# A change to a kernel

A Trainium2 kernel in raw Bass. Each change is traced through the code before it is run; then its result is given, and at the end why.

## The inputs

From the reference program:

~~~python
kernel_name = 'mk_macaron_d2_jaxref_r8_cb9c9f'
~~~

The reference program's inputs, by name, type and shape:

~~~text
L0_attn_hidden_states: float32 [1, 1024, 512]
L0_attn_in_proj_w: float32 [18560, 512]
L0_attn_conv_w: float32 [10240, 1, 4]
L0_attn_conv_b: float32 [10240]
L0_attn_dt_bias: float32 [128]
L0_attn_D: float32 [128]
L0_attn_norm_w: float32 [8192]
L0_attn_out_proj_w: float32 [512, 8192]
L0_ffn_kernel: bool [512, 512]
L0_ffn_scale: float32 []
L1_attn_Wq: float32 [512, 512]
L1_attn_Wk: float32 [128, 512]
L1_attn_Wv: float32 [128, 512]
L1_attn_Wo: float32 [512, 512]
L1_ffn_k0: bool [512, 512]
L1_ffn_s0: float32 []
L1_ffn_k1: bool [512, 512]
L1_ffn_s1: float32 []
L1_ffn_k2: bool [512, 512]
L1_ffn_s2: float32 []
~~~

## The kernel

This version passes the check below. Parts that the changes do not touch are left out, as marked.

~~~python
import math
from contextlib import ExitStack
import numpy as np
import concourse.bass as bass
from concourse import mybir
F32 = mybir.dt.float32
BF16 = mybir.dt.bfloat16
U8 = mybir.dt.uint8
I32 = mybir.dt.int32
ALU = mybir.AluOpType
ACT = mybir.ActivationFunctionType
AX = mybir.AxisListType
P = 128
S = 1024
D = 512
NT = S // P
KT = D // P
BANK = 512
EPS = 1e-5
NH = 128
HD = 64
NS = 128
NG = 8
HG = NH // NG
INTER = NH * HD
GW = INTER // NG
XT = GW // P
CT = XT + 2
CONV_DIM = INTER + 2 * NG * NS
TAPS = 4
NU = 2 * NT
HU = HG // 2
DT_MIN, DT_MAX = 0.001, 100.0
AH = 32
# ... lines 35 to 67 left out
def layer_norm(nc, env, X, hT, stack):
    with ExitStack() as ctx:
        sb = lambda n, s, t: ctx.enter_context(nc.sbuf_tensor(f"{stack}_{n}", s, t))
        sem = lambda n: ctx.enter_context(nc.semaphore(f"{stack}_{n}"))
# ... lines 72 to 79 left out
        with nc.Block() as block:
            @block.vector
            def _(dve):
# ... lines 83 to 88 left out
                dve.tensor_scalar(var_eps[:], mean_var[:, :, 1], EPS, None, ALU.add).then_inc(var_done, 1)
                dve.wait_ge(rstd_done, 1)
                for t in range(NT):
                    if t >= 2:
                        dve.wait_ge(turned_done, t - 1)
                    dve.tensor_scalar(normed[:, t % 2, :], X[:, t, :], mean_var[:, t, 0:1], rstd[:, t:t + 1],
                                      ALU.subtract, ALU.mult).then_inc(normed_done, 1)
# ... lines 96 to 109 left out
            def _(act):
                for t in range(NT):
                    act.wait_ge(turned_done, t + 1)
                    act.activation(hT[:, :, t * P:(t + 1) * P], turned[t % 2][:], ACT.Copy).then_inc(hT_done, 1)
        clear(nc, (stats_done, aggr_done, var_done, rstd_done, normed_done, turned_done, hT_done))
def ffn_one(nc, env, X, hT, kernel_u8, scale, stack):
    with ExitStack() as ctx:
        sb = lambda n, s, t: ctx.enter_context(nc.sbuf_tensor(f"{stack}_{n}", s, t))
        sem = lambda n: kept_semaphore(env, ctx.enter_context(nc.semaphore(f"{stack}_{n}")))
# ... lines 119 to 131 left out
        def _(dve):
# ... lines 133 to 139 left out
            for t in range(NT):
                dve.wait_ge(product_done, t + 1)
                dve.scalar_tensor_tensor(out=X[:, t, :], in0=product[t % 2][:], scalar=half_scale[:, 0:1],
                                         in1=X[:, t, :], op0=ALU.mult, op1=ALU.add).then_inc(added, 1)
        @block.tensor
        def _(pe):
            pe.wait_ge(weight_done, KT)
            for t in range(NT):
                if t >= 2:
                    pe.wait_ge(added, t - 1)
                for k in range(KT):
                    last = pe.matmul(product[t % 2][:], hT[:, k, t * P:(t + 1) * P], weight[:, k, :],
                                     start=(k == 0), stop=(k == KT - 1))
                last.then_inc(product_done, 1)
def ffn_three(nc, env, X, hT, kernels_u8, scales, stack):
    NL = 3
    HALVES = S // BANK
    with ExitStack() as ctx:
        sb = lambda n, s, t: ctx.enter_context(nc.sbuf_tensor(f"{stack}_{n}", s, t))
        sem = lambda n: kept_semaphore(env, ctx.enter_context(nc.semaphore(f"{stack}_{n}")))
# ... lines 160 to 175 left out
        def _(dve):
# ... lines 177 to 180 left out
            for n in range(NL):
                for k in range(KT):
                    if n == 0:
                        dve.tensor_scalar(weight[:, n, k, :], bits[:, n, k, :], 2.0, -1.0, ALU.mult,
                                          ALU.add).then_inc(weight_done, 1)
                    else:
                        dve.tensor_scalar(weight[:, n, k, :], bits[:, n, k, :], env.factor2[:, k:k + 1],
                                          env.minus_factor[:, k:k + 1], ALU.mult, ALU.add).then_inc(weight_done, 1)
            for t in range(NT):
                dve.wait_ge(product_done, NHID + t + 1)
                dve.scalar_tensor_tensor(out=X[:, t, :], in0=product[t % 4][:], scalar=scale[:, 2:3],
                                         in1=X[:, t, :], op0=ALU.mult, op1=ALU.add).then_inc(added, 1)
        @block.tensor
        def _(pe):
            n_product = 0
            for n in range(2):
                src = hT if n == 0 else hidden[:, 0]
# ... lines 198 to 235 left out
def mamba(nc, env, X, hT):
    CONV, GATE = "conv", "gate"
    PAIRS = ((CONV, XT), (CONV, 0), (GATE, 0), (CONV, 2), (GATE, 2), (CONV, 4), (GATE, 4), (CONV, 6), (GATE, 6))
    NP = len(PAIRS)
    LAST_CONV = NP - 2
# ... lines 241 to 246 left out
    UG = NU
    TOTAL = NG * NU
    with ExitStack() as ctx:
# ... lines 250 to 255 left out
        cs = sb("cs", [P, NT, NH])
# ... lines 257 to 264 left out
        gate = sb("gate", [P, XT, S])
        b_tok = sb("b_tok", [P, NT, NS])
        cb = sb("cb", [P, NT, P])
        mix = sb("mix", [P, 3, HU, P])
# ... lines 269 to 273 left out
        t_sums = sb("t_sums", [P, 3, KH, BANK])
        state = sb("state", [P, 2, BANK])
        squares_mem = sb("squares", [P, XT * P])
        square_all = env.spare
        ms, rstd = env.spare8
        ps_x = ctx.enter_context(nc.psum_tensor("m_ps_x", [P, 2, BANK], F32))
        ps_y = ctx.enter_context(nc.psum_tensor("m_ps_y", [P, 2, BANK], F32))
        ps_c = ctx.enter_context(nc.psum_tensor("m_ps_c", [P, 2, BANK], F32))
        ps_d = ctx.enter_context(nc.psum_tensor("m_ps_d", [P, 2, BANK], F32))
        ps_xT, ps_ssq = [ps_y[:, 0], ps_y[:, 1]], ps_x[:, 0, 0:1]
        ps_off, ps_diag = ps_c[:, 0], ps_c[:, 1]
        ps_state, ps_out = ps_d[:, 0], [ps_x[:, 1], ps_d[:, 1]]
        squares = squares_mem[:, 0:4 * P].rearrange("p (i l) -> p i l", i=4)
# ... lines 287 to 293 stand in the diff
        s_sums = lambda p: s_first if p == 0 else s_odd if p % 2 else s_even
        h_lo, h_hi = hT[:, 0:KH], hT[:, KH:KT]
        b_11, b_21, b_22 = h_lo[:, :, 0:BANK], h_hi[:, :, 0:BANK], h_hi[:, :, BANK:S]
        t_1, t_2, t_3, t_4 = h_lo[:, :, BANK:S], t_sums[:, 0], t_sums[:, 1], t_sums[:, 2]
        by_chunk = lambda ps: ps[:].rearrange("p a (c h) -> p (a c) h", h=P)
        dt_in, params_in, out_w_in = sem("dt_in"), sem("params_in"), sem("out_w_in")
        proj_w_in = [sem(f"proj_w_in{i}") for i in range(RING)]
        rows_out, mix_in, fade_in = sem("rows_out"), [sem(f"mix_in{i}") for i in range(3)], [sem("fade_in0"), sem("fade_in1")]
        dt_prod, dt_step, dt_acted, da_done, sums_done, sums_read = (
            sem("dt_prod"), sem("dt_step"), sem("dt_acted"), sem("da_done"), sem("sums_done"), sem("sums_read"))
        t_done, s_done, prod_done, p1_kept, u_done, c_done, raw_kept, first_tap, tap_step, conv_done, xbc_done = (
            sem("t_done"), sem("s_done"), sem("prod_done"), sem("p1_kept"), sem("u_done"), sem("c_done"), sem("raw_kept"), sem("first_tap"), sem("tap_step"), sem("conv_done"), sem("xbc_done"))
        gate_done, w_scaled = sem("gate_done"), sem("w_scaled")
        b_turned, b_done, cb_prod, cb_done = sem("b_turned"), sem("b_done"), sem("cb_prod"), sem("cb_done")
# ... lines 308 to 317 left out
        c_at = lambda g, p: 3 * (g * NP + p)
        u_at = lambda g, p: 2 * (g * NP + p)
        prod_at = lambda g, p: 7 * (g * NP + p)
        off_at = lambda g, u: g * LATE + u - 1
        state_at = lambda g, u: g * LATE + u + 1
        faded_at = lambda g, u: g * (LATE - 2) + u - 1
        step_at = lambda g, u: g * (5 * LATE + 2 * 4) + (4 * u if u < 2 else 8 + 5 * (u - 2))
        read_at = lambda U: step_at(U // NU, U % NU)
        program = ctx.enter_context(ExitStack())
        block = program.enter_context(nc.Block())
        dt_w = xdt[:].rearrange("p a b c d -> p (a b c d)")[:, 0:KT * NH].rearrange("p (k h) -> p k h", k=KT)
        dt_bias = mix[:].rearrange("p a h l -> p (a h l)")[:, 0:NH]
        da = gate[:].rearrange("p a b -> p (a b)")[:, 4 * NT * NH:5 * NT * NH].rearrange("p (c h) -> p c h", c=NT)
# ... lines 331 to 337 stand in the diff
        def by_pair(a, c, g, half):
            return a[:, c, g * HG + half * HU:g * HG + (half + 1) * HU].rearrange("p (x i) -> p i x", x=2) \
                .unsqueeze(3).to_broadcast([P, 4, 2, HD])
# ... lines 341 to 347 stand in the diff
            return one[:, 0:BANK], one[:, BANK:S], two[:, 0:BANK], two[:, BANK:S]
        def scaled_x(slot):
            return xdt[:, slot]
        def by_two(a):
            return a.rearrange("p (i x d) -> p i x d", i=4, x=2)
        @block.sync
        def _(sp):
            sp.dma_start(dt_w, env.dram["dt_w"].rearrange("(k p) h -> p k h", p=P)).then_inc(dt_in, 16)
            sp.dma_start(dt_bias, env.dram["dt_bias"].partition_broadcast(P)).then_inc(dt_in, 16)
            for n in range(RING):
                sp.dma_start(w_proj[:, n], env.dram["w_proj"][0, n]).then_inc(proj_w_in[n], 16)
            sp.dma_start(conv_p[:], env.dram["conv_p"]).then_inc(params_in, 16)
            sp.dma_start(norm_w[:], env.dram["norm_w"]).then_inc(params_in, 16)
            sp.dma_start(d_col[:], env.dram["d_col"]).then_inc(params_in, 16)
            sp.dma_start(w_out[:], env.dram["w_out"][0]).then_inc(out_w_in, 16)
            sp.wait_ge(sums_read, 5)
            for q in range(2 * NG):
                rows = slice(q * NT, (q + 1) * NT)
                heads = slice(q * HU, (q + 1) * HU)
                sp.dma_start(env.cs_rows[rows].rearrange("c (h l) -> h c l", h=HU), cs_T[heads]).then_inc(rows_out, 16)
                sp.dma_start(env.fade_rows[rows].rearrange("c (h l) -> h c l", h=HU), fade_T[heads]).then_inc(rows_out, 16)
            sp.wait_ge(rows_out, 16 * 4 * NG)
            for g in range(NG):
                for u in range(NU):
                    c, half = u // 2, u % 2
                    U = g * UG + u
# ... lines 374 to 382 stand in the diff
                        if U >= 2:
                            sp.wait_ge(y_step, read_at(U - 1))
                        for x in range(2):
                            sp.dma_start(fade[x * HD:(x + 1) * HD, u % 2],
                                         env.fade_rows[row, x * BANK:(x + 1) * BANK].partition_broadcast(HD)).then_inc(
                                             fade_in[u % 2], 16)
        @block.tensor
        def _(pe):
            def strassen(g, p):
                n = g * NP + p
                a, b, c, d = banks[p % 2]
                w = w_proj[:, n % RING]
                a_11, a_12, a_22 = w[:, 0:KH, 0:P], w[:, KH:KT, 0:P], w[:, KH:KT, P:2 * P]
                s_1, s_2, s_3, s_4 = (s_sums(p)[:, i] for i in range(4))
                def product(out, weights, tokens, start, stop):
                    for k in range(KH):
                        last = pe.matmul(out, weights[:, k, :], tokens[:, k, :], start=start and k == 0,
# ... lines 400 to 408 stand in the diff
                    pe.wait_ge(ms_done, g * NT)
                    pe.wait_ge(added, g * NT)
                    pe.wait_ge(state_done, g * LATE)
                elif p >= 2:
                    pe.wait_ge(raw_kept if PAIRS[p - 2][0] == CONV else gate_done, done_11(g, p - 2))
                    pe.wait_ge(u_done, u_at(g, p - 2) + 1)
                product(a, a_11, b_11, True, False)
                if p == 0 and g:
# ... lines 417 to 428 stand in the diff
                if p == NP - 1:
                    turn_b(g)
                    b_times_c(g)
                pe.wait_ge(u_done, u_at(g, p) + 2)
                product(c, a_22, t_4, False, True)
                pe.wait_ge(c_done, c_at(g, p) + 1)
                product(d, s_4, b_22, False, True)
            def turn_b(g):
                pe.wait_ge(xbc_done, g * CT + 1)
                pe.wait_ge(raw_kept, done_11(g, LAST_CONV))
                pe.wait_ge(u_done, u_at(g, LAST_CONV) + 1)
                for c in range(NT):
                    last = pe.transpose(ps_x[:, c // 4, (c % 4) * P:(c % 4 + 1) * P],
                                        xbc[:, XT, c * P:(c + 1) * P], env.ident[:])
                last.then_inc(b_turned, 1)
            def b_times_c(g):
                pe.wait_ge(xbc_done, g * CT + 2)
                pe.wait_ge(c_done, c_at(g, LAST_CONV) + 3)
                for c in range(NT):
                    last = pe.matmul(ps_d[:, c // 4, (c % 4) * P:(c % 4 + 1) * P], xbc[:, XT, c * P:(c + 1) * P],
                                     xbc[:, XT + 1, c * P:(c + 1) * P], start=True, stop=True)
                last.then_inc(cb_prod, 1)
            def turn_x(g, u):
                c, half = u // 2, u % 2
                pe.wait_ge(xbc_done, g * CT + 2 + 4 * half + 4)
                if u >= 2:
                    pe.wait_ge(x_read, g * UG + u - 1)
                elif u:
                    pe.wait_ge(u_done, u_at(g, NP - 1) + 1)
                else:
                    pe.wait_ge(gate_done, done_11(g, NP - 1))
# ... lines 460 to 462 left out
            def products(g, u):
                c, half = u // 2, u % 2
                U = g * UG + u
                if u == 0:
                    pe.wait_ge(c_done, c_at(g, NP - 1) + 3)
                    pe.wait_ge(b_done, g + 1)
                else:
                    pe.wait_ge(y_step, read_at(U))
# ... lines 471 to 476 left out
                pe.wait_ge(mix_done, U + 1)
                pe.wait_ge(x_read, U + 1)
                for i in range(4):
                    for x in range(2):
                        last = pe.matmul(ps_diag[x * HD:(x + 1) * HD, i * P:(i + 1) * P], xdt[:, u % 2, i, x, :],
                                         mix[:, u % 3, 4 * x + i, :], start=True, stop=True)
                last.then_inc(y_prod, 1)
                if c < NT - 1:
# ... lines 485 to 487 left out
                    else:
                        pe.wait_ge(cb_done, g + 1)
                    pe.matmul(ps_state, b_tok[:, c, :], xdec[:], start=True, stop=True).then_inc(state_prod, 1)
# ... lines 491 to 497 left out
            def output(g, u):
                c, half = u // 2, u % 2
                pe.wait_ge(y_done, g * UG + u + 1)
                if u == 0:
                    pe.wait_ge(w_scaled, (g + 1) * XT)
                    pe.wait_ge(cb_done, g + 1)
                if half == 0 and c >= 2:
                    pe.wait_ge(added, g * NT + c - 1)
                elif u == 0:
                    pe.wait_ge(b_done, g + 1)
                for i in range(4):
                    last = pe.matmul(ps_out[c % 2], gate[:, half * 4 + i, c * P:(c + 1) * P], w_out[:, half * 4 + i, :],
                                     start=(half == 0 and i == 0), stop=(half == 1 and i == 3))
                last.then_inc(out_prod, 1)
            pe.wait_ge(dt_in, 32)
            for c in range(NT):
                for k in range(KT):
                    last = pe.matmul(by_chunk(ps_c)[:, c, :], hT[:, k, c * P:(c + 1) * P], dt_w[:, k, :],
                                     start=(k == 0), stop=(k == KT - 1))
            last.then_inc(dt_prod, 1)
            for g in range(NG):
                for p in range(NP):
                    strassen(g, p)
                    if g == 0 and p == 3:
                        pe.wait_ge(da_done, 1)
                        pe.wait_ge(c_done, c_at(0, 3) + 3)
                        for ps, mask in ((ps_c, env.upto), (ps_d, env.after)):
                            for c in range(NT):
                                last = pe.matmul(by_chunk(ps)[:, c, :], mask[:], da[:, c], start=True, stop=True)
                            last.then_inc(sums_done, 1)
                        pe.wait_ge(sums_read, 1)
                        for c in range(NT):
                            last = pe.matmul(by_chunk(ps_c)[:, c, :], env.ones[:], da[:, c], start=True, stop=True)
                        last.then_inc(sums_done, 1)
                        pe.wait_ge(sums_read, 2)
                        for c in range(NT):
                            last = pe.matmul(by_chunk(ps_d)[:, c, :], da[:, c], env.upto[:], start=True, stop=True)
# ... lines 535 to 548 left out
        def _(pool):
            def weight_sums(g, p):
                n = g * NP + p
# ... lines 552 to 555 left out
                elif p == 0 and g:
                    pool.wait_ge(mix_done, g * UG)
                elif p == 1:
                    if g:
                        pool.wait_ge(y_prod, g * UG)
                        pool.wait_ge(dec_done, g * LATE)
                    else:
                        pool.wait_ge(dt_prod, 1)
                elif p == 2 and g:
                    pool.wait_ge(sq_done, g * UG)
                    pool.wait_ge(sq_summed, g * UG)
                pool.wait_ge(proj_w_in[n % RING], 16 * (n // RING + 1))
                pool.tensor_tensor(out[:, 0], a_21, a_22, ALU.add).then_inc(s_done, 1)
                pool.wait_ge(s_done, 4 * n + 1)
                pool.tensor_tensor(out[:, 1], out[:, 0], a_11, ALU.subtract).then_inc(s_done, 1)
                pool.tensor_tensor(out[:, 2], a_11, a_21, ALU.subtract).then_inc(s_done, 1)
                pool.wait_ge(s_done, 4 * n + 3)
                pool.tensor_tensor(out[:, 3], a_12, out[:, 1], ALU.subtract).then_inc(s_done, 1)
            weight_sums(0, 0)
            for g in range(NG):
                def decayed(u):
                    c, half = u // 2, u % 2
                    if c < NT - 1:
                        pool.wait_ge(x_read, g * UG + u + 1)
# ... lines 580 to 583 left out
                for p in range(1, NP):
# ... lines 585 to 590 left out
                for u in range(NU):
                    c, half = u // 2, u % 2
                    U = g * UG + u
# ... lines 594 to 604 left out
                    pool.wait_ge(sq_done, U + 1)
                    if U:
                        pool.wait_ge(sq_summed, U)
                    pool.tensor_tensor(square_two[:], squares[:, 0:2], squares[:, 2:4], ALU.add).then_inc(sq_step, 1)
                    pool.wait_ge(sq_step, U + 1)
                    if U >= 2:
                        pool.wait_ge(chunk_summed, U // 2)
                    pool.tensor_tensor(square_sum[:, half], square_two[:, 0], square_two[:, 1], ALU.add).then_inc(sq_summed, 1)
                    if half:
                        pool.wait_ge(sq_summed, U + 1)
                        pool.wait_ge(ssq_prod, g * NT + c)
                        pool.tensor_tensor(square_all[:], square_sum[:, 0], square_sum[:, 1], ALU.add).then_inc(chunk_summed, 1)
# ... lines 617 to 619 left out
        def _(act):
            def keep_p1(g, p):
# ... lines 622 to 624 left out
                if p == 0 and g:
                    act.wait_ge(out_prod, g * UG - 1)
                    act.wait_ge(sq_done, g * UG - 1)
                elif p == 1 and g:
                    act.wait_ge(y_prod, g * UG)
                elif kind == CONV and p >= 3:
                    act.wait_ge(conv_done, g * CT + convs_before(p))
                elif kind == GATE and j == 2:
                    act.wait_ge(conv_done, g * CT + 2)
                elif kind == GATE and j == 0 and g:
                    act.wait_ge(out_prod, g * UG)
                    act.wait_ge(sq_done, g * UG)
                elif kind == GATE and g == 0 and j == 4:
                    act.wait_ge(sums_done, 4)
                elif kind == GATE and g == 0 and j == 6:
# ... lines 640 to 644 left out
            def tap(g, p, n):
# ... lines 646 to 652 left out
                elif g and i == 1:
                    act.wait_ge(off_done, g * LATE)
                elif g and i == 2:
                    act.wait_ge(y_step, read_at(g * UG))
# ... lines 657 to 666 left out
            def open_rest(g, p):
                one_hi, two = halves(p)[1], gate[:, PAIRS[p][1] + 1]
# ... lines 669 to 672 left out
            def next_load(n):
                if RING <= n < NG * NP:
                    act.dma_start(w_proj[:, n % RING], env.dram["w_proj"][n // NP, n % NP]).then_inc(proj_w_in[n % RING], 16)
            def decays(g, u):
                c, half = u // 2, u % 2
                U = g * UG + u
                act.wait_ge(mix_in[u % 3], 16 * (g * (6 if u % 3 == 0 else 5) + u // 3 + 1))
                h0 = g * HG + half * HU
                for h in range(HU):
                    act.activation(mix[:, u % 3, h, :], mix[:, u % 3, h, :], ACT.Relu, bias=cs[:, c, h0 + h:h0 + h + 1],
                                   scale=-1.0).then_inc(lag_done, 1)
                act.wait_ge(lag_done, HU * (U + 1))
                act.activation(mix[:, u % 3], mix[:, u % 3], ACT.Exp, scale=-1.0).then_inc(exp_done, 1)
            def square(g, u):
                c, half = u // 2, u % 2
                U = g * UG + u
                act.wait_ge(y_done, U + 1)
                if U:
                    act.wait_ge(sq_step, U)
                act.activation(squares, gated(c, half), ACT.Square, scale=float(GW) ** -0.5).then_inc(sq_done, 1)
            def scale_weights(g, tiles):
# ... lines 694 to 699 stand in the diff
            act.activation(u_, e, ACT.Exp, scale=-1.0).then_inc(dt_acted, 1)
            act.wait_ge(dt_step, 2)
            act.activation(ln, e, ACT.Ln).then_inc(dt_acted, 1)
            act.wait_ge(params_in, 48)
            for g in range(NG):
# ... lines 705 to 710 stand in the diff
                    if PAIRS[p][0] == CONV:
# ... lines 712 to 717 stand in the diff
                        act.wait_ge(b_turned, g + 1)
                        act.activation(b_tok[:], by_chunk(ps_x), ACT.Copy).then_inc(b_done, 1)
                    if PAIRS[p][0] == CONV:
                        tap(g, p, 0)
                        tap(g, p, 1)
                    else:
                        open_rest(g, p)
                    if p == 2 and g:
                        act.dma_start(w_out[:], env.dram["w_out"][g]).then_inc(out_w_in, 16)
                    if g == 0 and p == 3:
                        act.wait_ge(sums_done, 1)
                        act.activation(cs[:], by_chunk(ps_c), ACT.Copy).then_inc(sums_read, 1)
                        act.wait_ge(sums_done, 2)
                        act.activation(decay_out[:], by_chunk(ps_d), ACT.Exp).then_inc(sums_read, 1)
                        act.wait_ge(sums_done, 3)
                        act.activation(decay_chunk[:], by_chunk(ps_c), ACT.Exp).then_inc(sums_read, 1)
# ... lines 734 to 744 stand in the diff
                    square(g, u)
        @block.vector
        def _(dve):
            def middle_sums(g, p):
                one_lo, one_hi, two_lo, two_hi = halves(p)
                a, b, c, d = banks[p % 2]
                dve.wait_ge(prod_done, prod_at(g, p) + 2)
                dve.wait_ge(p1_kept, g * NP + p + 1)
                dve.tensor_tensor(one_hi, b, two_lo, ALU.add).then_inc(u_done, 1)
                dve.wait_ge(prod_done, prod_at(g, p) + 3)
                dve.wait_ge(u_done, u_at(g, p) + 1)
                dve.tensor_tensor(two_hi, c, one_hi, ALU.add).then_inc(u_done, 1)
                dve.wait_ge(prod_done, prod_at(g, p) + 4)
                dve.wait_ge(u_done, u_at(g, p) + 2)
                dve.tensor_tensor(two_hi, d, two_hi, ALU.add).then_inc(c_done, 1)
            def last_sums(g, p):
# ... lines 761 to 763 left out
                dve.tensor_tensor(two_lo, c, one_hi, ALU.add).then_inc(c_done, 1)
                dve.wait_ge(prod_done, prod_at(g, p) + 7)
                dve.wait_ge(c_done, c_at(g, p) + 2)
                dve.tensor_tensor(one_hi, d, one_hi, ALU.add).then_inc(c_done, 1)
            def convolve(g, p, half):
                i = convs_before(p) + half
                j = PAIRS[p][1] + half
                src = raw_tiles(p)[half]
                dve.wait_ge(first_tap, g * CT + i + 1)
                for n in range(1, TAPS):
                    acc = xbc[:, j, n:S]
                    op = dve.scalar_tensor_tensor(out=acc, in0=src[:, 0:S - n],
                                                  scalar=conv_p[:, g, j, TAPS - 1 - n:TAPS - n], in1=acc,
                                                  op0=ALU.mult, op1=ALU.add)
                    if n < TAPS - 1:
                        op.then_inc(tap_step, 1)
                        dve.wait_ge(tap_step, (g * CT + i) * (TAPS - 2) + n)
                    else:
                        op.then_inc(conv_done, 1)
            def inputs(g, u):
                c, half = u // 2, u % 2
                U = g * UG + u
                dve.wait_ge(x_turned, U + 1)
                if U >= 2:
# ... lines 788 to 793 stand in the diff
            def outputs(g, u):
                c, half = u // 2, u % 2
                U = g * UG + u
                at = step_at(g, u)
                diag = ps_diag.rearrange("p (i l) -> p i l", i=4)
                dve.wait_ge(y_prod, U + 1)
                if u or g:
                    dve.wait_ge(y_done, U)
                if c:
                    dve.wait_ge(off_done, off_at(g, u))
                    dve.wait_ge(fade_in[u % 2], 32 * (g * (LATE // 2) + u // 2))
                    dve.tensor_tensor(faded[:], ps_off.rearrange("p (i l) -> p i l", i=4), fade[:, u % 2],
                                      ALU.mult).then_inc(y_step, 1)
                    at += 1
                for i in range(4):
                    dve.scalar_tensor_tensor(out=y[:, i, :], in0=xbc[:, half * 4 + i, c * P:(c + 1) * P],
                                             scalar=d_col[:, g, half * 4 + i:half * 4 + i + 1], in1=diag[:, i, :],
                                             op0=ALU.mult, op1=ALU.add).then_inc(y_step, 1)
                dve.wait_ge(y_step, at + 4)
                if c:
                    dve.tensor_tensor(y[:], faded[:], y[:], ALU.add).then_inc(y_summed, 1)
                    dve.wait_ge(y_summed, off_at(g, u))
                dve.wait_ge(gate_done, (g + 1) * SILUS)
                dve.tensor_tensor(gated(c, half), y[:], gated(c, half), ALU.mult).then_inc(y_done, 1)
                if c < NT - 1:
                    dve.wait_ge(state_prod, state_at(g, u))
                    if c:
                        dve.wait_ge(state_faded, faded_at(g, u))
                        dve.tensor_tensor(state[:, half], ps_state, state[:, half], ALU.add).then_inc(state_done, 1)
                    else:
                        dve.tensor_copy(state[:, half], ps_state).then_inc(state_done, 1)
            def mean_square(g, c):
                dve.wait_ge(ssq_prod, g * NT + c + 1)
                dve.tensor_scalar(ms[:, c:c + 1], ps_ssq, EPS, None, ALU.add).then_inc(ms_done, 1)
            def add_out(g, c):
                dve.wait_ge(out_prod, g * UG + 2 * c + 2)
# ... lines 830 to 857 stand in the diff
                dve.tensor_scalar(dt[:], r, DT_MIN, DT_MAX, ALU.max, ALU.min).then_inc(dt_step, 1)
                dve.wait_ge(dt_step, 8)
                dve.tensor_tensor(da, dt[:], over_tiles(env.minus_rank[:]), ALU.mult).then_inc(da_done, 1)
            dve.wait_ge(params_in, 48)
# ... lines 862 to 884 stand in the diff
                    if u >= 3 and u % 2 == 1:
                        mean_square(g, u // 2 - 1)
                add_out(g, NT - 2)
                mean_square(g, NT - 1)
                add_out(g, NT - 1)
        program.close()
        clear(nc, sems)
def attention(nc, env, X, hT):
    clear(nc, env.kept)
    env.kept.clear()
    with ExitStack() as ctx:
        keep = lambda n, s, t=F32: ctx.enter_context(nc.sbuf_tensor(f"a_{n}", s, t))
        qT = keep("qT", [P, AH, S], BF16)
        kT = keep("kT", [P, KVH, S], BF16)
# ... lines 899 to 901 left out
        attention_inputs(nc, env, X, hT, qT, kT, v, q_tok, k_sums)
        mixed = hT[:].rearrange("p k s -> p (k s)").rearrange("p (t h d) -> p t h d", t=NT, h=AH)
        attention_heads_fast(nc, env, X, qT, kT, v, mixed, q_tok, k_sums)
        check_extremes(nc, env)
        attention_heads_general(nc, env, qT, kT, v, mixed)
        attention_output(nc, env, X, mixed)
def attention_inputs(nc, env, X, hT, qT, kT, v, q_tok, k_sums):
# ... lines 909 to 911 left out
    with ExitStack() as ctx:
        sb = lambda n, s, t=F32: ctx.enter_context(nc.sbuf_tensor(f"ai_{n}", s, t))
        sem = lambda n: ctx.enter_context(nc.semaphore(f"ai_{n}"))
# ... lines 915 to 944 left out
        def _(pe):
            pe.wait_ge(w_in, 32)
            for t in range(NT + 1):
                if t < NT:
# ... lines 949 to 951 left out
                    for out, w in ((ps_q, w_q), (ps_kv, w_kv)):
                        for k in range(KT):
                            last = pe.matmul(out[:], hT[:, k, t * P:(t + 1) * P], w[:, k, :],
# ... lines 955 to 991 left out
        def _(dve):
# ... lines 993 to 1000 left out
            for t in range(NT):
# ... lines 1002 to 1008 left out
                dve.tensor_tensor(turned_qk, turned_qk, qk_sin[:].rearrange("p h d -> p (h d)"), ALU.add).then_inc(rope, 1)
# ... lines 1010 to 1014 left out
                dve.tensor_tensor(rest[:, 0], turned_qk, part[:, 0], ALU.subtract).then_inc(split, 1)
# ... lines 1016 to 1018 left out
                dve.tensor_tensor(rest[:, 1], rest[:, 0], part[:, 1], ALU.subtract).then_inc(split, 1)
# ... lines 1020 to 1036 left out
def attention_heads_general(nc, env, qT, kT, v, mixed):
    ROUNDS = TOPK // 8
    with ExitStack() as ctx:
# ... lines 1040 to 1057 left out
        bias_done, e_done, p_done, t_done, pT_done, o_done, inv_done, out_done = (
            sem("bias_done"), sem("e_done"), sem("p_done"), sem("t_done"), sem("pT_done"), sem("o_done"),
# ... lines 1060 to 1065 left out
        def _(pe):
# ... lines 1067 to 1081 left out
            with pe.If(pe.value_load(env.redo, min_val=0, max_val=1) > 0):
                with pe.Fori(0, KVH) as j:
                    with pe.Fori(0, REP) as i:
                        h = j * REP + i
                        scores(h, j, 0)
                        for t in range(NT):
# ... lines 1088 to 1091 left out
                            for q in range(NQ[t]):
# ... lines 1093 to 1097 left out
                                last.then_inc(t_done, 1)
# ... lines 1099 to 1104 left out
        def _(act):
            with act.If(act.value_load(env.redo, min_val=0, max_val=1) > 0):
                with act.Fori(0, AH) as h:
                    for t in range(NT):
# ... lines 1109 to 1120 left out
                        for q in range(NQ[t]):
                            n = QB[t] + q
                            w = min(4, t + 1 - 4 * q)
                            act.wait_ge(t_done, h * QB[NT] + n + 1 + ONE)
                            act.activation(pT[:, n % 2, 0:w, :], ps_t[n % 2][:, 0:w, :], ACT.Copy).then_inc(pT_done, 1)
        @block.vector
        def _(dve):
            TS = (NT - 1) * ROUNDS
            with dve.If(dve.value_load(env.redo, min_val=0, max_val=1) > 0):
                with dve.Fori(0, AH) as h:
                    for t in range(NT):
# ... lines 1132 to 1159 left out
                        dve.tensor_scalar(mixed[:, t, h, :], ps_o[t % 2][:], inv[:, t % 2:t % 2 + 1], None,
                                          ALU.mult).then_inc(out_done, 1)
def check_extremes(nc, env):
    with ExitStack() as ctx:
# ... lines 1164 to 1172 left out
        def _(dve):
            dve.tensor_scalar(excess[:, 0], env.most, -float(TOPK), None, ALU.add).then_inc(done, 1)
            dve.tensor_scalar(excess[:, 1], env.least, -1.0, TOPK - 8.0, ALU.mult, ALU.add).then_inc(done, 1)
# ... lines 1176 to 1188 left out
def attention_heads_fast(nc, env, X, qT, kT, v, mixed, q_tok, k_sums):
# ... lines 1190 to 1209 left out
    with ExitStack() as ctx:
# ... lines 1211 to 1276 left out
        def _(pe):
# ... lines 1278 to 1317 left out
            def turned_rows(h, half):
# ... lines 1319 to 1321 left out
                elif half or h:
# ... lines 1323 to 1387 left out
        def _(act):
            def count(h, k, t):
                if t == 1 and k == 0:
                    act.wait_ge(guessed, h + 1)
                elif t == 1:
# ... lines 1393 to 1432 left out
        def _(pool):
            steps = [0]
            mean, mean_square, squared_mean, reach, variance, root, offset = (guess[:, i] for i in range(7))
            def first_cut(h):
# ... lines 1437 to 1444 left out
                pool.tensor_tensor(variance, mean_square, squared_mean, ALU.subtract).then_inc(own, 1)
# ... lines 1446 to 1451 left out
                pool.tensor_tensor(trial[:, r, 0], mean, offset, ALU.add).then_inc(guessed, 1)
                pool.wait_ge(own, at + 8)
                pool.wait_ge(guessed, h + 1)
                pool.tensor_tensor(bracket[:, r, 0, 0], trial[:, r, 0], reach, ALU.subtract).then_inc(own, 1)
                pool.tensor_tensor(bracket[:, r, 1, 0], trial[:, r, 0], reach, ALU.add).then_inc(own, 1)
                pool.wait_ge(own, at + 10)
                steps[0] = at + 10
            def move(h, k):
                at, r = steps[0], h % RING
                pool.wait_ge(counted, (MOVE_AT[h, k] + 1) * W)
                pool.tensor_tensor(trial[:, r, 1], signs[:, r], table[:, 2], ALU.subtract).then_inc(own, 1)
                pool.tensor_tensor(toward[:, 0], table[:, 4], signs[:, r], ALU.subtract).then_inc(own, 1)
# ... lines 1464 to 1475 left out
                pool.tensor_tensor(bracket[:, r], kept[:], moved_in[:], ALU.add).then_inc(own, 1)
                pool.wait_ge(own, at + 8)
                pool.tensor_tensor(missed[:, 1], missed[:, 0], side[:, 0], ALU.add).then_inc(own, 1)
                pool.wait_ge(own, at + 9)
                pool.tensor_tensor(between[:], bracket[:, r, 1], bracket[:, r, 0], ALU.subtract).then_inc(own, 1)
# ... lines 1481 to 1490 left out
                if k < COUNTS - 1:
                    pool.tensor_tensor(trial[:, r, 0], trial[:, r, 0], slope[:, 2], ALU.add).then_inc(moved, 1)
                    pool.wait_ge(moved, MOVE_AT[h, k] + 1)
                else:
                    if h >= 2:
                        pool.wait_ge(take_done, (h - 1) * W)
                    pool.tensor_tensor(cut[:, h % 2], trial[:, r, 0], slope[:, 2], ALU.add).then_inc(cut_done, 1)
                    pool.sem_inc(moved, 1)
            def split_max(h):
# ... lines 1500 to 1505 left out
                pool.tensor_tensor(row_rest[:], row_max[:, h % 4], parts[:, :, 0], ALU.subtract).then_inc(own, 1)
# ... lines 1507 to 1509 left out
                pool.tensor_tensor(parts[:, :, 2], row_rest[:], parts[:, :, 1], ALU.subtract).then_inc(split_done, 1)
# ... lines 1511 to 1522 left out
        def _(dve):
# ... lines 1524 to 1531 left out
            def add_sample(h):
                dve.wait_ge(stats_done, 3 * h + 2)
                dve.tensor_reduce(stats[:, h % 2, 1], products[:], AX.X, ALU.add).then_inc(stats_done, 1)
            def evacuate(h, t):
# ... lines 1536 to 1543 left out
                dve.tensor_scalar(z[:, h % RING, cols(t)], ps_z[:, 0:(t + 1) * P], 0.0, NEG, ALU.add, ALU.max,
                                  accum_out=row_max[:, h % 4, t:t + 1]).then_inc(z_done, 1)
            def take(h, t):
# ... lines 1547 to 1550 left out
                dve.tensor_scalar(mark[:, (h * W + t) % 2, 0:(t + 1) * P], z[:, h % RING, cols(t)], cut[:, h % 2, t - 1:t], 0.0,
                                  ALU.is_ge, ALU.add, accum_out=taken_count[:, h, t - 1:t]).then_inc(take_done, 1)
            def pick(h, t):
# ... lines 1554 to 1558 left out
                dve.tensor_scalar(surplus[:, r], ranks[:], taken_count[:, h, t - 1:t], float(TOPK), ALU.add,
# ... lines 1560 to 1568 left out
            def divide(h):
# ... lines 1570 to 1574 left out
                dve.tensor_tensor(mixed[:, :, h, :], ps_o[:, :, 0:AD], inv[:].unsqueeze(2).to_broadcast([P, NT, AD]),
# ... lines 1576 to 1616 left out
def attention_output(nc, env, X, mixed):
    with ExitStack() as ctx:
        sb = lambda n, s, t=F32: ctx.enter_context(nc.sbuf_tensor(f"ao_{n}", s, t))
        sem = lambda n: ctx.enter_context(nc.semaphore(f"ao_{n}"))
# ... lines 1621 to 1632 left out
        def _(pe):
            for t in range(NT + 1):
                if t < NT:
                    if t >= 2:
                        pe.wait_ge(oT_done, t - 1)
                    for k in range(KT):
                        last = pe.transpose(ps_t[t % 2][:, k, :],
                                            mixed[:, t, 8 * k:8 * k + 8, :].rearrange("p h d -> p (h d)"), env.ident[:])
# ... lines 1641 to 1659 left out
        def _(dve):
            dve.wait_ge(x_in, 16)
            for t in range(NT):
                dve.wait_ge(prod, t + 1)
                dve.tensor_tensor(X[:, t, :], ps_x[t % 2][:], X[:, t, :], ALU.add).then_inc(added, 1)
PHASES = ("ffn0", "mamba", "ffn1", "mlp0", "attn", "mlp1")
def build(nc, args, out, phases=PHASES):
    with ExitStack() as ctx:
# ... lines 1668 to 1675 left out
        hT = sb("hT", [P, KT, S])
# ... lines 1677 to 1681 left out
        env.ident, env.upto, env.after, env.ones = (masks[:, i] for i in range(4))
# ... lines 1683 to 1708 left out
        for n, phase in enumerate(phases):
            layer_norm(nc, env, X, hT, f"ln{n}")
            if phase.startswith("ffn"):
                ffn_one(nc, env, X, hT, env.dram["ffn_k"], env.dram["ffn_s"], phase)
            elif phase == "mamba":
                mamba(nc, env, X, hT)
            elif phase == "attn":
                attention(nc, env, X, hT)
            else:
                ffn_three(nc, env, X, hT, (env.dram["k0"], env.dram["k1"], env.dram["k2"]), (env.dram["s0"], env.dram["s1"], env.dram["s2"]), phase)
        with nc.semaphore("out_done") as out_done, nc.Block() as block:
# ... lines 1720 to 1739 left out
    earlier = np.broadcast_to((np.arange(NT - 1) + 1.0) * P, n.shape)
# ... lines 1741 to 1753 left out
def layout(inp):
    x = {n: np.asarray(a) for n, a in inp.items()}
    wT = x["L0_attn_in_proj_w"].T
    cs = INTER + CONV_DIM
# ... lines 1758 to 1762 left out
    w_xbc = per_group(wT[:, INTER:cs])
# ... lines 1764 to 1769 left out
    arrays = {
# ... lines 1771 to 1773 left out
        "dt_bias": x["L0_attn_dt_bias"], "dt_w": wT[:, cs:],
# ... lines 1775 to 1793 left out
~~~

## The check

Each version is built for the chip and then run in the instruction-level simulator with its race detector on. The run must end, and the outputs must be finite and agree with the reference within bounds. A version can fail by a data race, a semaphore race, a deadlock, NaN or inf, wrong values, a read of memory that it has not written, or a refusal by the build. The simulator fills memory that was never written with NaN and refuses most reads of bytes that still belong to an earlier tile.

## Change 1, to the kernel above

~~~diff
--- before.py
+++ after.py
@@ -287,7 +287,7 @@
         square_two = squares_mem[:, 4 * P:6 * P].rearrange("p (i l) -> p i l", i=2)
         square_sum = squares_mem[:, 6 * P:8 * P].rearrange("p (i l) -> p i l", i=2)
         banks = [(ps_y[:, 0], ps_y[:, 1], ps_c[:, 0], ps_c[:, 1]), (ps_x[:, 0], ps_x[:, 1], ps_d[:, 0], ps_d[:, 1])]
-        raw = mix[:, 1:3].rearrange("p a h l -> p a (h l)")
+        raw = [b_tok[:].rearrange("p c n -> p (c n)"), mix[:, 2].rearrange("p h l -> p (h l)")]
         by_s = lambda a: a.rearrange("p (n k c) -> p n k c", n=4, k=KH)
         s_first, s_odd, s_even = (by_s(cb[:].rearrange("p c l -> p (c l)")), by_s(xdt[:].rearrange("p a i x d -> p (a i x d)")),
                                   by_s(squares_mem[:]))
@@ -331,7 +331,7 @@
         z = gate[:].rearrange("p a b -> p (a b)")[:, 6 * NT * NH:7 * NT * NH].rearrange("p (c h) -> p c h", c=NT)
         e = gate[:].rearrange("p a b -> p (a b)")[:, 7 * NT * NH:8 * NT * NH].rearrange("p (c h) -> p c h", c=NT)
         u_ = gate[:].rearrange("p a b -> p (a b)")[:, 5 * NT * NH:6 * NT * NH].rearrange("p (c h) -> p c h", c=NT)
-        ln = b_tok[:]
+        ln = cs[:]
         r = decay_out[:]
         cs_T, fade_T = z, e
         over_tiles = lambda a: a.unsqueeze(1).to_broadcast([P, NT, NH])
@@ -341,7 +341,7 @@
         def gated(c, half):
             return gate[:, half * 4:half * 4 + 4, c * P:(c + 1) * P]
         def raw_tiles(p):
-            return (gate[:, 2], gate[:, 3]) if p == 0 else (raw[:, 0], raw[:, 1])
+            return (gate[:, 2], gate[:, 3]) if p == 0 else (raw[0], raw[1])
         def halves(p):
             kind, j = PAIRS[p]
             one, two = raw_tiles(p) if kind == CONV else (gate[:, j], gate[:, j + 1])
@@ -374,9 +374,9 @@
                     row = (g * 2 + half) * NT + c
                     if u >= 3:
                         sp.wait_ge(y_prod, U - 2)
-                    elif u:
+                    elif u == 2:
                         sp.wait_ge(conv_done, (g + 1) * CT)
-                    elif g:
+                    elif g and u == 0:
                         sp.wait_ge(y_prod, U)
                     sp.dma_start(mix[:, u % 3], env.cs_rows[row].partition_broadcast(P)).then_inc(mix_in[u % 3], 16)
                     if c:
@@ -400,9 +400,6 @@
                                          stop=stop and k == KH - 1, skip_group_check=True)
                     last.then_inc(prod_done, 1)
                 pe.wait_ge(proj_w_in[n % RING], 16 * (n // RING + 1))
-                if n == 0:
-                    pe.wait_ge(dt_prod, 1)
-                    pe.wait_ge(t_done, 4)
                 if p == 0 and g:
                     pe.wait_ge(x_read, g * UG)
                 elif p == 1 and g:
@@ -417,12 +414,17 @@
                     square_total(g - 1, NT - 1)
                     output(g - 1, NU - 1)
                 pe.wait_ge(s_done, 4 * (n + 1))
+                if n == 0:
+                    pe.wait_ge(t_done, 2)
                 product(b, s_2, t_2, True, True)
                 if p == 0 and g:
                     pe.wait_ge(y_step, read_at(g * UG))
                 elif p >= 2:
                     pe.wait_ge(c_done, c_at(g, p - 2) + 3)
                 product(c, s_3, t_3, True, False)
+                if n == 0:
+                    pe.wait_ge(t_done, 4)
+                    pe.wait_ge(dt_step, 1)
                 product(d, s_1, t_1, True, False)
                 pe.wait_ge(p1_kept, n + 1)
                 product(a, a_12, b_21, False, True)
@@ -694,6 +696,7 @@
                 act.wait_ge(out_w_in, 16 * (g + 1))
                 for j in tiles:
                     act.activation(w_out[:, j, :], w_out[:, j, :], ACT.Copy, scale=norm_w[:, g, j:j + 1]).then_inc(w_scaled, 1)
+            SCALED = {3: (0, 1, 2), 5: (3, 4, 5), 7: (6, 7)}
             act.wait_ge(dt_step, 1)
             act.activation(e, z, ACT.Abs).then_inc(dt_acted, 1)
             act.wait_ge(dt_acted, 1)
@@ -705,6 +708,10 @@
                 for p in range(NP):
                     keep_p1(g, p)
                     next_load(g * NP + p + RING - 1)
+                    if p == (2 if g else NP - 1):
+                        decays(g, 0)
+                    if g and p == 6:
+                        decays(g, 1)
                     before = p - 1 if p and PAIRS[p - 1][0] == CONV else None
                     if before is not None:
                         silu(g, before, 0)
@@ -712,6 +719,8 @@
                         keep_11(g, p)
                     else:
                         open_11(g, p)
+                    if p in SCALED:
+                        scale_weights(g, SCALED[p])
                     if before is not None:
                         silu(g, before, 1)
                     if p == NP - 1:
@@ -734,11 +743,8 @@
                         act.wait_ge(sums_done, 4)
                         act.activation(cs_T, by_chunk(ps_d), ACT.Copy).then_inc(sums_read, 1)
                         act.activation(fade_T, by_chunk(ps_d), ACT.Exp).then_inc(sums_read, 1)
-                    if 3 <= p < 7:
-                        scale_weights(g, (2 * p - 6, 2 * p - 5))
-                    if p == (4 if g else NP - 1):
-                        decays(g, 0)
-                decays(g, 1)
+                if g == 0:
+                    decays(g, 1)
                 for u in range(NU):
                     if u + 2 < NU:
                         decays(g, u + 2)
@@ -788,6 +794,9 @@
                     dve.wait_ge(y_prod, U - 1)
                     dve.wait_ge(dec_done, g * LATE + min(u - 1, LATE))
                 dve.tensor_tensor(scaled_x(u % 2), by_two(ps_xT[u % 2]), by_pair(dt, c, g, half), ALU.mult).then_inc(x_read, 1)
+            def mixed(g, u):
+                c = u // 2
+                U = g * UG + u
                 dve.wait_ge(exp_done, U + 1)
                 dve.tensor_tensor(mix[:, u % 3], mix[:, u % 3], cb[:, c, :].unsqueeze(1).to_broadcast([P, HU, P]),
                                   ALU.mult).then_inc(mix_done, 1)
@@ -830,28 +839,29 @@
                 dve.wait_ge(rstd_done, g * NT + c + 1)
                 dve.scalar_tensor_tensor(out=X[:, c, :], in0=ps_out[c % 2], scalar=rstd[:, c:c + 1],
                                          in1=X[:, c, :], op0=ALU.mult, op1=ALU.add).then_inc(added, 1)
+            dve.tensor_tensor(t_3, b_22, t_1, ALU.subtract).then_inc(t_done, 1)
+            dve.wait_ge(t_done, 1)
+            dve.tensor_tensor(t_2, t_3, b_11, ALU.add).then_inc(t_done, 1)
+            dve.wait_ge(t_done, 2)
+            dve.tensor_tensor(t_4, b_21, t_2, ALU.subtract).then_inc(t_done, 1)
             dve.wait_ge(dt_prod, 1)
+            dve.tensor_tensor(t_1, t_1, b_11, ALU.subtract).then_inc(t_done, 1)
             dve.wait_ge(dt_in, 32)
             dve.tensor_tensor(z, by_chunk(ps_c), over_tiles(dt_bias), ALU.add).then_inc(dt_step, 1)
-            dve.tensor_tensor(t_3, b_22, t_1, ALU.subtract).then_inc(t_done, 1)
-            dve.wait_ge(t_done, 1)
-            dve.tensor_tensor(t_1, t_1, b_11, ALU.subtract).then_inc(t_done, 1)
-            dve.wait_ge(t_done, 2)
-            dve.tensor_tensor(t_2, b_22, t_1, ALU.subtract).then_inc(t_done, 1)
-            dve.wait_ge(t_done, 3)
-            dve.tensor_tensor(t_4, b_21, t_2, ALU.subtract).then_inc(t_done, 1)
-            dve.wait_ge(dt_acted, 2)
-            dve.tensor_scalar(e, u_, 1.0, None, ALU.add).then_inc(dt_step, 1)
-            dve.wait_ge(dt_step, 2)
-            dve.tensor_scalar(r, e, -1.0, 1e-30, ALU.add, ALU.max).then_inc(dt_step, 1)
-            def finish_dt():
+            def shifted():
+                dve.wait_ge(dt_acted, 2)
+                dve.tensor_scalar(e, u_, 1.0, None, ALU.add).then_inc(dt_step, 1)
+                dve.wait_ge(dt_step, 2)
+                dve.tensor_scalar(r, e, -1.0, 1e-30, ALU.add, ALU.max).then_inc(dt_step, 1)
                 dve.wait_ge(dt_step, 3)
                 dve.wait_ge(dt_acted, 3)
                 dve.reciprocal(e, r).then_inc(dt_step, 1)
+            def logs():
                 dve.wait_ge(dt_step, 4)
                 dve.tensor_tensor(ln, ln, u_, ALU.mult).then_inc(dt_step, 1)
                 dve.wait_ge(dt_step, 5)
                 dve.tensor_tensor(ln, ln, e, ALU.mult).then_inc(dt_step, 1)
+            def finish_dt():
                 dve.wait_ge(dt_step, 6)
                 dve.scalar_tensor_tensor(out=r, in0=z, scalar=0.0, in1=ln, op0=ALU.max, op1=ALU.add).then_inc(dt_step, 1)
                 dve.wait_ge(dt_step, 7)
@@ -862,23 +872,32 @@
             for g in range(NG):
                 for p in range(NP):
                     before = p - 1 if p and PAIRS[p - 1][0] == CONV else None
-                    if before is not None:
+                    late = g == 0 and p in (1, 2)
+                    if before is not None and not late:
                         convolve(g, before, 0)
                     middle_sums(g, p)
-                    if g == 0 and p == 1:
+                    if g == 0 and p == 0:
+                        shifted()
+                    if g == 0 and p == 3:
                         finish_dt()
+                    if before is not None and late:
+                        convolve(g, before, 0)
                     if before is not None:
                         convolve(g, before, 1)
                     if p == NP - 1:
                         dve.wait_ge(cb_prod, g + 1)
                         dve.tensor_tensor(cb[:], by_chunk(ps_d), env.upto[:].unsqueeze(1).to_broadcast([P, NT, P]),
                                           ALU.mult).then_inc(cb_done, 1)
+                        dve.wait_ge(cb_done, g + 1)
+                        mixed(g, 0)
                     last_sums(g, p)
-                dve.wait_ge(cb_done, g + 1)
+                    if g == 0 and p == 0:
+                        logs()
                 inputs(g, 0)
                 for u in range(NU):
                     if u + 1 < NU:
                         inputs(g, u + 1)
+                        mixed(g, u + 1)
                     outputs(g, u)
                     if u >= 4 and u % 2 == 0:
                         add_out(g, u // 2 - 2)
~~~

### Trace

1. The diff, hunk by hunk.
- `raw` becomes `b_tok` (raw[0]) and `mix[:, 2]` (raw[1]).
- `ln` moves from `b_tok` to `cs`; `raw_tiles` follows the new list.
- SP: the `conv_done` wait applies to u == 2 only, `y_prod` to u == 0 with g, and u == 1 has no wait.
- PE, n == 0: the waits on `dt_prod` and `t_done` 4 ahead of the products go. `t_done` 2 now stands before product b, and `t_done` 4 with `dt_step` 1 before product d.
- ACT: `SCALED` moves `scale_weights` to p = 3, 5, 7. `decays(g, 0)` moves to p = 2 (p = 8 for g = 0) and `decays(g, 1)` to p = 6 (after the pairs for g = 0).
- DVE: `mixed` is split from `inputs`. The t sums are reordered. The dt chain is cut into `shifted`, `logs` and `finish_dt`, called after parts of pairs 0 and 3. Two early convolutions move behind `middle_sums`.

2. `b_tok` as raw[0]. For g >= 1, can pair 1 overwrite `b_tok` while PE still reads it in `ps_state`? `keep_p1` has `elif p == 1 and g: act.wait_ge(y_prod, g * UG)`. The last state matmul is at u = 13, and PE issues the y products of u = 14 and 15 after it. The Trainium skill's TensorE page says matmuls start and complete in program order, so 16 more `y_prod` cover it. DVE's first write there, `one_hi`, follows `p1_kept`. Closed.
The final `b_tok` copy at p = 8 comes after both `silu` calls for pair 7, whose waits are left out. PE's `turn_b` waits `xbc_done` only to g * CT + 1, so the protection of raw[0] rests on `silu(g, 7, 0)`, unseen; no finding.

3. `mix` slots. u = 15 uses slot 0, u = 13 slot 1, u = 14 slot 2. For g >= 1, SP waits `y_prod` U = 16g at u = 0, and u = 1 is issued later on the same sequencer, so both slots are free. u = 2 waits `conv_done` 10(g + 1), which frees raw[1]. u = 3 waits `y_prod` 16g + 1, when slot 0 has been read by u = 0. For g = 0, `dt_bias` in slot 0 was read long before `sums_read` 5. The load counts per slot are 6, 5, 5, as `decays` expects. Closed.

4. `ln = cs[:]`. Is `cs` overwritten before the ln values are consumed? ACT copies into `cs` after `sums_done` 1, which PE gives after `da_done`, itself after the last read of `ln` in `finish_dt`. Closed.

5. The t sums. t_3 = b_22 - t_1, t_2 = t_3 + b_11 and t_4 = b_21 - t_2 agree algebraically with the old t_2 = b_22 - (t_1 - b_11). The in-place t_1 update changes hT, which PE's dt product reads, and it follows `dve.wait_ge(dt_prod, 1)`. PE waits `t_done` 2 before t_2 and t_3, and 4 before t_1. The SBUF operands are ordered.

6. PSUM for n == 0. `banks[0]` gives a = ps_y[0], b = ps_y[1], c = ps_c[0], d = ps_c[1]. The dt products fill ps_c: chunks 0–3 in bank 0, 4–7 in bank 1. DVE reads all of it in `dve.tensor_tensor(z, by_chunk(ps_c), over_tiles(dt_bias), ALU.add).then_inc(dt_step, 1)`.
Is that read finished before PE writes ps_c[0]? The new PE order is: product a; `s_done` 4; `t_done` 2; product b; `product(c, s_3, t_3, True, False)`; only then `pe.wait_ge(t_done, 4)` and `pe.wait_ge(dt_step, 1)`.
`t_done` 2 comes from t_2, issued ahead of `wait_ge(dt_prod, 1)` and of z. `s_done` comes from Pool, whose printed waits at n = 0 do not involve z (lines 552 to 555 are left out, but Pool's `dt_prod` wait belongs to p == 1). `proj_w_in` comes from a DMA that does not wait. So nothing printed orders product c after the z read.
Before the change, z preceded the t sums on DVE's queue and `t_done` 4 was waited ahead of every product, which covered it. Now product c, with start set, may overwrite the dt values in ps_c[0] while or before DVE reads them. The Trainium skill's PSUM page calls for guarding every pair of engines by bank and quadrant, and an overlap there is a collision. By rough time z may often end first: after `dt_prod`, DVE does t_1 and z while PE does products a and b. That is timing, not a semaphore. Finding: an unordered write and read of ps_c[0].

7. Product d after `dt_step` 1: ps_c[1] and t_1 are both covered. Closed.

8. The dt chain. Before its group loop ACT does Abs (`dt_acted` 1) and Exp (2), then `act.wait_ge(dt_step, 2)`, Ln (3), and only then `keep_p1(0, 0)`. DVE gives `dt_step` 1 with z. Who gives 2? `shifted()`, called after `middle_sums(0, 0)`. That one starts with `prod_done` 2 and then `dve.wait_ge(p1_kept, g * NP + p + 1)`, which is 1.
Does someone other than ACT raise `p1_kept`? The incrementing line is left out. DVE and PE both wait on it, Pool cannot read PSUM, and the function named for it, `keep_p1`, is ACT's. So ACT waits for `dt_step` 2 from DVE, and DVE waits for `p1_kept` 1 from ACT: a cycle on every schedule, given that increment. The lines between the two ACT hunks are unchanged, so Ln did not move. Second finding.

9. Which is reached first? PE's first `pe.wait_ge(p1_kept, 1)` stands after products c and d, and neither needs `dt_step` 2. Product c therefore runs, unordered with z, before the engines come to rest in the cycle of step 8.

10. Remaining places. `scale_weights` covers 3 + 3 + 2 = 8 tiles in order; for g >= 1 the load of `w_out` is issued at p == 2, before p == 3, and guarded by `out_w_in`. `mixed(g, 0)` at p = 8 waits `exp_done` 16g + 1; `decays(g, 0)` comes earlier on ACT and needs only the SP load. It reads `cb` after `cb_done`. Nothing further.

11. Weighing. Two faults stand: product c overwriting ps_c[0] with no order against DVE's z read, and the ACT–DVE cycle over `dt_step` 2 and `p1_kept` 1. The cycle holds on every schedule, but it shows only once the engines stall. The missing order is a property of the semaphores, not of timing, and its write is executed earlier. The forecast is that the race detector reports ps_c first, with the hang as the close alternative.

Verdict before the run: it fails with a data race (chance of passing: 3 in 100).

### Result

The version failed with a data race.

~~~text
PsumBankConflict: PSUM bank conflict (core 0): DVE READ(m_ps_c) and the earlier PE WRITE(m_ps_c) both use PSUM bank 4, partitions 0-31, and nothing orders them: the earlier instruction is PE instruction #134 and engine DVE is only synchronized with PE instructions through #128.
Prior Instruction I-1153 :  PE Matmult out=[dt.float32@m_ps_c_set:[[1024, 128], [1, 512]]] in=[dt.float32@m_t_sums_set+1536:[[3072, 128], [1, 512]], dt.float32@m_cb_set+640:[[1024, 128], [1, 128]]] start_tensor_calc=False stop_tensor_calc=False tile_size=(128, 128) tile_position=(0, 0)  update:S[m_prod_done]++1
Current Instruction I-12095 : DVE TensorTensor wait:S[m_dt_in]>=32 out=[dt.float32@m_gate_set+6144:[[8192, 128], [1, 1024]]] in=[dt.float32@m_ps_c_set:[[1024, 128], [1, 1024]], dt.float32@m_mix_set:[[3072, 128], [0, 8], [1, 128]]] op=AluOpType.add  update:S[m_dt_step]++1
~~~

## Trying a fix

Step 6 found it: PE #134 is product c writing `m_ps_c` bank 4; DVE, synchronized through #128, reads it for z. `dt_step` 1 must precede product c. Step 8's cycle is mended too: `dt_step` 2 must come before DVE waits for `p1_kept`.

~~~diff
--- before.py
+++ after.py
@@ -422,8 +422,9 @@
                 elif p >= 2:
                     pe.wait_ge(c_done, c_at(g, p - 2) + 3)
+                if n == 0:
+                    pe.wait_ge(dt_step, 1)
                 product(c, s_3, t_3, True, False)
                 if n == 0:
                     pe.wait_ge(t_done, 4)
-                    pe.wait_ge(dt_step, 1)
                 product(d, s_1, t_1, True, False)
                 pe.wait_ge(p1_kept, n + 1)
@@ -849,9 +850,9 @@
             dve.wait_ge(dt_in, 32)
             dve.tensor_tensor(z, by_chunk(ps_c), over_tiles(dt_bias), ALU.add).then_inc(dt_step, 1)
+            dve.wait_ge(dt_acted, 2)
+            dve.tensor_scalar(e, u_, 1.0, None, ALU.add).then_inc(dt_step, 1)
+            dve.wait_ge(dt_step, 2)
+            dve.tensor_scalar(r, e, -1.0, 1e-30, ALU.add, ALU.max).then_inc(dt_step, 1)
             def shifted():
-                dve.wait_ge(dt_acted, 2)
-                dve.tensor_scalar(e, u_, 1.0, None, ALU.add).then_inc(dt_step, 1)
-                dve.wait_ge(dt_step, 2)
-                dve.tensor_scalar(r, e, -1.0, 1e-30, ALU.add, ALU.max).then_inc(dt_step, 1)
                 dve.wait_ge(dt_step, 3)
                 dve.wait_ge(dt_acted, 3)
~~~

Product c now follows the z read, while products a and b still run ahead of it. ACT gets `dt_step` 2 before DVE enters pair 0, so Ln and `keep_p1` can proceed. The reciprocal stays in `shifted`, and `dt_step` still counts 1 to 8 in order. The remaining risk is a later hazard on `b_tok` or the `mix` slots, where left-out waits matter; a pass is more likely. Chance of passing: 80 in 100.

The patched version passed the check.

The pass confirms that the two moves together suffice for this check; the patched version was not run on a chip. The patch cures the race. No run showed the cycle of step 8 or tested its hunk alone, so that hunk is not proven. Given up: product c no longer runs ahead of the z read, and the two DVE operations that give `dt_step` 2 and 3 stand before pair 0 again. The reciprocal stays where change 1 put it, after the middle sums of pair 0.

## Why change 1 failed

The deciding rule, from the Trainium skill's PSUM page, is that two engines on one PSUM bank and quadrant need an order.

Before the change, PE waited for `t_done` 4 at n == 0 ahead of every product, and z stood before the t sums on DVE's queue.

A chip could be harmed, depending on timing. No semaphore stops product c from replacing dt sums or colliding with the read, and the PSUM page says that hardware does not arbitrate.

The trace in hindsight. The forecast was right, and step 6 decided it. Its estimate "z may often end first" was a guess. The message lists the product's write as the earlier access, so in this run the write came first.

Step 8's cycle was not reached, since the race ended the first run. It rests on the left-out increment of `p1_kept` and is likely real. The patched version does not have it: DVE gives `dt_step` 2 before pair 0. Step 9's ranking agrees with the first run. Step 2 leaves raw[0] at the final `b_tok` copy to the unseen `silu` waits, and the run of the patched version reports nothing there.

To carry over. When a blanket wait before a series of PSUM products is split into later, narrower waits, list for each product the last access by another engine to its output bank, and check that the waits standing before that product on its queue cover that access and not only the product's SBUF operands.
